# A change to a kernel

A Trainium2 kernel in raw Bass. Each change is traced through the code before it is run; then its result is given, and at the end why.

## The inputs

From the reference program:

~~~python
kernel_name = 'mk_perceiver_d2_seqx_r4_52f1ef'
~~~

The reference program's inputs, by name, type and shape:

~~~text
x: float32 [8, 64, 256]
ctx_1024: float32 [8, 1024, 256]
mask_BxSxS2_bk0: bool [8, 64, 1024]
L0_xattn_Wq: float32 [256, 256]
L0_xattn_Wkv: float32 [512, 256]
L0_xattn_Wo: float32 [256, 256]
L0_xattn_nbias: float32 [1]
L0_attn_W_B: float32 [256, 256]
L0_attn_b_B: float32 [256]
L0_attn_W_C: float32 [256, 256]
L0_attn_b_C: float32 [256]
L0_attn_W_dt1: float32 [256, 64]
L0_attn_b_dt1: float32 [64]
L0_attn_W_dt2: float32 [64, 256]
L0_attn_b_dt2: float32 [256]
L0_attn_omega_base: float32 [256]
L0_attn_D: float32 [256]
L0_attn_W_out: float32 [256, 256]
L0_attn_b_out: float32 [256]
L0_ffn_q_w: float32 [256, 256]
L0_ffn_q_b: float32 [256]
L0_ffn_k_w: float32 [256, 128]
L0_ffn_k_b: float32 [128]
L0_ffn_v_w: float32 [256, 128]
L0_ffn_v_b: float32 [128]
L0_ffn_o_w: float32 [256, 256]
L0_ffn_o_b: float32 [256]
L0_ffn_router_w: float32 [256, 8]
L0_ffn_router_b: float32 [8]
L0_ffn_w1: float32 [8, 256, 512]
L0_ffn_b1: float32 [8, 512]
L0_ffn_w2: float32 [8, 512, 256]
L0_ffn_b2: float32 [8, 256]
L1_xattn_w_q: float32 [256, 1024]
L1_xattn_w_k: float32 [256, 1024]
L1_xattn_w_v: float32 [256, 1024]
L1_xattn_w_o: float32 [1024, 256]
L1_attn_Wq: float32 [256, 512]
L1_attn_bq: float32 [512]
L1_attn_Wk: float32 [256, 512]
L1_attn_bk: float32 [512]
L1_attn_Wv: float32 [256, 512]
L1_attn_bv: float32 [512]
L1_attn_Wo: float32 [512, 256]
L1_attn_bo: float32 [256]
L1_attn_alpha: float32 [8, 64]
L1_attn_aug_param: float32 [1, 8, 64]
L1_attn_ln_scale: float32 [256]
L1_attn_ln_bias: float32 [256]
L1_ffn_Wg: float32 [256, 8]
L1_ffn_bg: float32 [8]
L1_ffn_W1: float32 [8, 256, 1024]
L1_ffn_b1: float32 [8, 1024]
L1_ffn_W2: float32 [8, 1024, 256]
L1_ffn_b2: float32 [8, 256]
~~~

## The kernel

This version passes the check below. Parts that the changes do not touch are left out, as marked.

~~~python
import concourse.bass as bass
from concourse import mybir
from contextlib import ExitStack
F32 = mybir.dt.float32
F32R = mybir.dt.float32r
BF16 = mybir.dt.bfloat16
U8 = mybir.dt.uint8
ALU = mybir.AluOpType
ACT = mybir.ActivationFunctionType
AX = mybir.AxisListType.X
P = 128
B, T, D = 8, 64, 256
NT = B * T
TT = NT // P
DC = D // P
S = 1024
KT = S // P
E = 8
# ... lines 19 to 35 left out
    def step(ins, wait=True):
# ... lines 37 to 41 left out
class Core:
    def __init__(self, nc, ctx):
        self.nc, self.ctx, self.sems = nc, ctx, []
        self.x = self.sb("resid", [P, TT, D])
        self.xn = self.sb("xn", [P, TT, D])
# ... lines 47 to 65 left out
    def warm(self, bank, count):
        for _ in range(count):
            self.nc.tensor.matmul(self.bank(bank)[:, 0:P], self.ident[:], self.ident[:], start=True, stop=True)
    def bank(self, i):
        return self.ps[i // 2][:, 512 * (i % 2):512 * (i % 2) + 512]
class Norm:
    def __init__(self, core, tag):
# ... lines 73 to 75 left out
        self.xn = core.sem(tag + "_xn_ready")
# ... lines 77 to 84 left out
    def vector_norm(self, eng, step, src, dst, eps, ready, first=0):
# ... lines 86 to 89 left out
        for j in range(TT):
            nc.vector.tensor_scalar(dst[:, j, :], src[:, j, :], c.meanvar[:, j, 0:1], c.rstd[:, j:j + 1],
                                    ALU.subtract, ALU.mult).then_inc(ready, 1)
# ... lines 93 to 99 left out
    def vector(self, eng, step, first=0):
        c, nc = self.c, self.c.nc
        self.vector_norm(eng, step, c.x, c.xn, LN_EPS, self.xn, first)
# ... lines 103 to 121 left out
    def tensor(self, eng, warm=12, between=0):
        c, nc = self.c, self.c.nc
        c.warm(7, warm)
        self.tensor_turn(eng)
        c.warm(7, between)
        eng.wait_ge(self.xnT, DC)
    def tensor_turn(self, eng):
        c, nc = self.c, self.c.nc
        for j in range(TT):
            eng.wait_ge(self.xn, j + 1)
            for k in range(DC):
                last = nc.tensor.transpose(c.bank(k)[:, j * P:(j + 1) * P], c.xn[:, j, k * P:(k + 1) * P],
                                           c.ident[:])
            last.then_inc(self.xnT_psum, 1)
def product3(nc, out, a, b, start, stop, skip=False):
    for n, (i, j) in enumerate(((0, 0), (0, 1), (1, 0))):
        last = nc.tensor.matmul(out, a[i], b[j], start=start and n == 0, stop=stop and n == 2,
                                skip_group_check=skip)
    return last
def xattn0(core, x_d, ctxT_d, maskT_d, wqT_d, wkvT_d, woT_d, nbias_d):
# ... lines 142 to 145 left out
    NU, NP = 4, 4
# ... lines 147 to 149 left out
    with ExitStack() as ctx:
# ... lines 151 to 173 left out
        pr = sb("pr", [P, NP, H * T])
# ... lines 175 to 244 left out
        def _(act):
# ... lines 246 to 281 left out
            def squares(n):
                act.wait_ge(u_ready, n + 1)
                if n >= NP:
                    act.wait_ge(pv, n - NP + 1)
                A.activation(pr[:, n % NP, :], u[:, n % NU, :], ACT.Square, bias=nb[:],
# ... lines 287 to 337 left out
        def _(dve):
            V = nc.vector
            step = stepper(dve, dve_step)
            def remainder_first(h, c):
                half = slice(512 * h, 512 * h + 512)
                dve.wait_ge(hi_ready, DC * h + c + 1)
                V.tensor_tensor(ctx_lo[0][:, c, half], ctxT[:, c, half], ctx_hi[0][:, c, half].bitcast(F32),
                                ALU.subtract).then_inc(lo_ready, 1)
            def remainder_weights(i):
                cols = slice(D * i, D * i + D)
                dve.wait_ge(w_hi, i + 1)
                V.tensor_tensor(wkv_lo[:, :, cols], wkv[:, :, cols], wkv_hi[:, :, cols].bitcast(F32), ALU.subtract
                                ).then_inc(w_lo, 1)
            def remainder(b, c):
                dve.wait_ge(hi_ready, split_count(b, c))
                V.tensor_tensor(ctx_lo[b % 2][:, c, :], ctxT[:, c, :], ctx_hi[b % 2][:, c, :].bitcast(F32),
                                ALU.subtract).then_inc(lo_ready, 1)
# ... lines 355 to 390 left out
            norm.vector_norm(dve, step, x, core.xn, LN_EPS, norm.xn)
# ... lines 392 to 418 left out
        def _(pe):
# ... lines 420 to 460 left out
            def outputs(n):
                b, k = n // KT, n % KT
                bank = core.bank(6 + b % 2)
                prob = pr[:, n % NP, :].rearrange("p (r c g t) -> p r c g t", r=RT, c=DC, g=2)
# ... lines 465 to 471 left out
                for c in range(DC):
                    for g in range(2):
                        col = T * (2 * c + g)
                        for j in range(4):
                            last = t.matmul(bank[32 * j:32 * j + 32, col:col + T], v[b % 2][:, k, 8 * c + 2 * j + g, :],
                                            prob[:, j, c, g, :], start=k == 0 and c == 0 and g == 0,
                                            stop=k == KT - 1, skip_group_check=True)
# ... lines 479 to 494 left out
            core.warm(7, 15)
# ... lines 496 to 532 left out
            core.warm(0, 7)
            project(TT - 1)
def log1p_factors():
# ... lines 536 to 542 left out
    pairs += [(-(p + q) / 2, -((p - q) / 2) ** 2) for p, q in zip(real[::2], real[1::2])]
    return float(poly.coef[-1]), pairs
def memory0(core, a):
# ... lines 546 to 550 left out
    with ExitStack() as ctx:
# ... lines 552 to 581 left out
        x, xn, xnT = core.x, core.xn, core.xnT
# ... lines 583 to 598 left out
        def _(pool):
# ... lines 600 to 615 left out
            pool.wait_ge(norm.xn, TT)
            step(g.tensor_tensor(base[:], xn[:], bc(skip[:], 1, TT), ALU.mult))
# ... lines 618 to 647 left out
        def _(dve):
# ... lines 649 to 660 left out
            def reduce(h):
                dve.wait_ge(phi_psum, h + 1)
                step(V.tensor_scalar(part(turns, h), sums(2, h), MAGIC, None, ALU.add))
                V.scalar_tensor_tensor(part(below, h), part(turns, h), MAGIC, sums(2, h), ALU.subtract, ALU.subtract
# ... lines 665 to 682 left out
            for h in range(HALVES):
                dve.wait_ge(b_psum, h + 1)
                step(V.tensor_tensor(part(content, h), sums(4, h), part(xn, h), ALU.mult), h == 1)
# ... lines 686 to 702 left out
        def _(pe):
# ... lines 704 to 706 left out
            def bias(bank, i):
                t.matmul(core.bank(bank), share[:], bc(rows[:, i, :], 1, 2), start=True,
                         stop=False, skip_group_check=True)
            def project(first, lhsT, w, j):
                for c in range(DC):
                    last = t.matmul(tile(first, j), lhsT[:, c, j * P:(j + 1) * P], w[:, c, :], start=False,
                                    stop=c == DC - 1, skip_group_check=True)
# ... lines 714 to 724 left out
            core.warm(7, 3)
# ... lines 726 to 775 left out
class Gate:
# ... lines 777 to 798 left out
    def vector(self, dve, step):
        V = self.c.nc.vector
# ... lines 801 to 807 left out
        V.tensor_tensor(p[:], p[:], bc(self.mx[:], 2, E), ALU.subtract).then_inc(self.shifted, 1)
# ... lines 809 to 842 left out
class Experts:
    LAG, RH, RG = 2, 4, 4
    def __init__(self, core, ctx, tag, gate, hidden, func, in_ready, in_count):
# ... lines 846 to 849 left out
        NF, HF = self.NF, self.NF // 2
# ... lines 851 to 895 left out
    def low(self, pool, e, i):
        raw, (hi, lo) = self.parts()[i]
        pool.wait_ge(self.hi[i], e + 1)
        self.c.nc.gpsimd.tensor_tensor(lo[:], raw[:], hi[:].bitcast(F32), ALU.subtract).then_inc(self.lo[i], 1)
# ... lines 900 to 912 left out
    def high(self, act, e, i):
        raw, (hi, _) = self.parts()[i]
        NF, HF = self.NF, self.HF
# ... lines 916 to 922 left out
    def scalar(self, act, inT):
        A, NF = self.c.nc.scalar, self.NF
# ... lines 925 to 946 left out
    def vector(self, dve, step, inT):
        V, x = self.c.nc.vector, self.c.x
        def low(e, f):
            dve.wait_ge(self.h_hi, self.NF * e + f + 1)
            V.tensor_tensor(self.hp[1][:, f % self.RG, :], self.h[:, f % self.RH, :],
                            self.hp[0][:, f % self.RG, :].bitcast(F32), ALU.subtract).then_inc(self.h_lo, 1)
# ... lines 953 to 965 left out
        V.tensor_tensor(self.inp[1][:], inT[:], self.inp[0][:].bitcast(F32), ALU.subtract).then_inc(self.in_lo, 1)
# ... lines 967 to 1034 left out
class Mixture:
    def __init__(self, core, ctx, tag, top, hidden, func, scale, in_ready, weights):
# ... lines 1037 to 1039 left out
        self.experts = Experts(core, ctx, tag, self.gate, hidden, func, in_ready, DC)
        self.pool_step, self.dve_step = core.sem(tag + "_pool_step"), core.sem(tag + "_dve_step")
    def prepare_sync(self, sp):
        self.gate.sync(sp, self.rw, self.rb)
        self.experts.sync_first(sp, self.w1, self.b1, self.w2, self.b2)
    def prepare_gpsimd(self, pool):
        self.gate.gpsimd(stepper(pool, self.pool_step))
        self.experts.gpsimd_first(pool)
    def prepare_scalar(self, act):
        self.experts.scalar_first(act)
    def run(self, inT, norm, finished):
        with self.c.nc.Block() as block:
            @block.sync
            def _(sp):
                self.experts.sync(sp, self.w1, self.w2)
            @block.gpsimd
            def _(pool):
                self.c.nc.clear_and_free_semaphores(finished)
                self.experts.gpsimd(pool)
            @block.scalar
            def _(act):
                if norm:
                    norm.scalar(act)
                self.experts.scalar(act, inT)
            @block.vector
            def _(dve):
# ... lines 1066 to 1068 left out
                self.experts.vector(dve, step, inT)
            @block.tensor
            def _(pe):
# ... lines 1072 to 1074 left out
                self.experts.tensor(pe)
                self.c.warm(0, 5)
def ffn0(core, a):
# ... lines 1078 to 1084 left out
    with ExitStack() as ctx:
# ... lines 1086 to 1091 left out
        x, xn, xnT = core.x, core.xn, core.xnT
        with ExitStack() as inner:
# ... lines 1094 to 1128 left out
            def _(pool):
# ... lines 1130 to 1144 left out
                pool.wait_ge(norm.xn, TT)
                g.tensor_tensor(x[:], x[:], xn[:], ALU.add).then_inc(x_hs, 1)
                mixture.prepare_gpsimd(pool)
            @block.scalar
            def _(act):
# ... lines 1150 to 1191 left out
                for j in range(TT):
# ... lines 1193 to 1197 left out
                    mixture.experts.high(act, 0, (0, 2, 1, 3)[j])
# ... lines 1199 to 1202 left out
            def _(dve):
# ... lines 1204 to 1208 left out
                def shifted(j):
# ... lines 1210 to 1212 left out
                    V.tensor_tensor(pr[:, j, :, :], sp, bc(mx[:, j, :], 2, T), ALU.subtract
# ... lines 1214 to 1323 left out
def xattn1(core, a, finished, early):
# ... lines 1325 to 1327 left out
    NG = HP // 2
    x, xn, xnT = core.x, core.xn, core.xnT
    with ExitStack() as ctx:
# ... lines 1331 to 1341 left out
        pr = [xn[:].rearrange("p j d -> p (j d)"), xnT[:].rearrange("p c n -> p (c n)")]
# ... lines 1343 to 1358 left out
        def dve_queries(dve, b, half):
            cols = slice(HALF * P * half, HALF * P * (half + 1))
            dve.wait_ge(qb_hi, 2 * b + half + 3)
            nc.vector.tensor_tensor(qb[1][:, :, cols], queries_of(b, half), qb[0][:, :, cols].bitcast(F32),
                                    ALU.subtract).then_inc(qb_lo, 1)
        def pool_features(pool, b):
            hi, lo = cT[b % 2]
            for i in range(4):
                c, cols = i // 2, slice(S // 2 * (i % 2), S // 2 * (i % 2 + 1))
                pool.wait_ge(t_hi, 2 * b + c + 1)
                nc.gpsimd.tensor_tensor(lo[:, c, cols], rawT[:, c, cols], hi[:, c, cols].bitcast(F32),
                                        ALU.subtract).then_inc(t_lo, 1)
# ... lines 1371 to 1401 left out
        with ExitStack() as inner:
# ... lines 1403 to 1491 left out
            def _(pool):
                nc.clear_and_free_semaphores(finished)
                for i in range(4):
                    pool.wait_ge(wk_hi, i + 1)
                    ps = slice(2 * i, 2 * i + 2)
                    nc.gpsimd.tensor_tensor(wk2[1][:, ps, :], wk[:, ps, :], wk2[0][:, ps, :].bitcast(F32),
                                            ALU.subtract).then_inc(wk_lo, 1)
                pool_features(pool, 0)
                early.gpsimd()
                def keys(b, c):
                    for i in range(2):
                        ks, cols = slice(KM // 2 * i, KM // 2 * (i + 1)), slice(c * P, c * P + P)
                        pool.wait_ge(n_hi, 2 * b + c + 1)
                        nc.gpsimd.tensor_tensor(cN[1][:, ks, cols], raw[:, ks, cols], cN[0][:, ks, cols].bitcast(F32),
                                                ALU.subtract).then_inc(n_lo, 1)
# ... lines 1507 to 1515 left out
                nc.gpsimd.tensor_tensor(wo2[1], wo, wo2[0].bitcast(F32), ALU.subtract).then_inc(wo_lo, 1)
# ... lines 1517 to 1629 left out
            def _(dve):
# ... lines 1631 to 1636 left out
                def low(n):
                    dve.wait_ge(hi_ready, n + 1)
                    nc.vector.tensor_tensor(moved(pT_lo, n), moved(pT_lo, n).bitcast(F32), moved(pT_hi, n).bitcast(F32),
                                            ALU.subtract).then_inc(lo_dve, 1)
                def rest(p):
                    dve.wait_ge(oT_act, p + 1)
                    nc.vector.tensor_tensor(o2[1][:, p % 4, :], core.bank(p % 4), o2[0][:, p % 4, :].bitcast(F32), ALU.subtract
                                            ).then_inc(oT_dve, 1)
                def query(p):
                    dve.wait_ge(q_hi, p + 1)
                    nc.vector.tensor_tensor(q2[1][p // 4][:, p % 4, :], core.bank(2 + p % 2),
                                            q2[0][p // 4][:, p % 4, :].bitcast(F32), ALU.subtract).then_inc(q_lo, 1)
# ... lines 1649 to 1652 left out
                def first_queries(i):
                    dve.wait_ge(qb_hi, i + 1)
                    nc.vector.tensor_tensor(qb[1][:, :, quarter(i)], qc[:, :, 0, quarter(i)],
                                            qb[0][:, :, quarter(i)].bitcast(F32), ALU.subtract).then_inc(qb_lo, 1)
# ... lines 1657 to 1717 left out
            def _(pe):
# ... lines 1719 to 1831 left out
                core.warm(0, 5)
def attn1(core, a, mixture, finished):
# ... lines 1834 to 1838 left out
    x, xn, xnT = core.x, core.xn, core.xnT
    with ExitStack() as ctx:
# ... lines 1841 to 1886 left out
        def _(pool):
# ... lines 1888 to 1909 left out
            pool.wait_ge(norm.xn, TT)
# ... lines 1911 to 1938 left out
        def _(dve):
# ... lines 1940 to 1953 left out
            V.tensor_tensor(at[:], lg, bc(mx[:], 2, H), ALU.subtract).then_inc(shifted, 1)
# ... lines 1955 to 1976 left out
            for j in range(TT):
                step(V.scalar_tensor_tensor(y[:, j, :], Y(j), core.meanvar[:, j, 0:1], lns[:], ALU.subtract, ALU.mult),
# ... lines 1979 to 1990 left out
        def _(pe):
# ... lines 1992 to 2003 left out
            pe.wait_ge(k_in, 16)
            pe.wait_ge(const, 4)
            def sums(c):
                pe.wait_ge(prod_ready, c + 1)
                for j in range(TT):
                    last = t.matmul(core.bank(0)[:, j * H:(j + 1) * H], prod[:, c, j * P:(j + 1) * P], sel[:, c, :],
                                    start=c == j == 0, stop=c == HC - 1, skip_group_check=True)
                return last
            def row(c):
                pe.wait_ge(atT_ready, 1)
                t.matmul(core.bank(2 + c), selT[:, c, :], atT[:], start=True, stop=True).then_inc(row_psum, 1)
            for c in range(HC):
                project(wk, 4, k_psum, prod_ready, c, c + 1)
                if c >= 1:
                    sums(c - 1)
            sums(HC - 1).then_inc(s_psum, 1)
            pe.wait_ge(v_in, 16)
            project(wv, 6, v_psum, v_ready, 0, 1)
            pe.wait_ge(at_ready, 1)
            for j in range(TT):
                last = t.transpose(core.bank(1)[0:H, j * P:(j + 1) * P], at[:, j, :], core.ident[:])
            last.then_inc(atT_psum, 1)
            project(wv, 6, v_psum, v_ready, 1, 2)
            row(0)
            row(1)
            project(wv, 6, v_psum, v_ready, 2, 3)
            row(2)
            project(wv, 6, v_psum, v_ready, 3, 4)
            row(3)
            pe.wait_ge(o_in, 16)
            pe.wait_ge(end_in, 48)
            pe.wait_ge(v_ready, HC)
            for j in range(TT):
                t.matmul(Y(j), share[:], bo[:], start=True, stop=False, skip_group_check=True)
            for c in range(HC):
                if c < HC - 1:
                    pe.wait_ge(o_ready, c + 1)
                else:
                    pe.wait_ge(last_ready, 1)
                for j in range(TT):
                    last = t.matmul(Y(j), prod[:, c, j * P:(j + 1) * P], wo[:, c, :], start=False, stop=c == HC - 1,
                                    skip_group_check=True)
                    if c == HC - 1:
                        last.then_inc(y_psum, 1)
            core.warm(2, 18)
            for j in range(TT):
                pe.wait_ge(x_out, j + 1)
# ... lines 2051 to 2056 stand in the diff
    def __init__(self, core, tag, w1_d):
        self.c, self.w1_d = core, w1_d
        self.w1 = core.sb(tag + "_w1_0", [P, DC, 8 * P])
        self.zero = core.sb(tag + "_zero", [P, D])
        self.y_rows = core.nc.dram_tensor(tag + "_y_rows", (self.SLOTS, D), F32).ap()
        self.x_rows = core.nc.dram_tensor(tag + "_x_rows", (self.SLOTS, D), F32).ap()
        sem = lambda name: core.sem(tag + "_" + name)
        self.w1_in, self.zeroed, self.zero_out = sem("w1_0_in"), sem("zeroed"), sem("zero_out")
    def gpsimd(self):
        self.c.nc.gpsimd.memset(self.zero[:], 0.0).then_inc(self.zeroed, 1)
    def sync(self, sp):
        sp.dma_start(self.w1[:], self.w1_d[0, :, :].rearrange("(c p) f -> p c f", p=P)).then_inc(self.w1_in, 16)
        sp.wait_ge(self.zeroed, 1)
        first = self.SLOTS - self.DIRECT * P
        sp.dma_start(self.y_rows[first:, :].rearrange("(i p) d -> p i d", p=P),
                     bc(self.zero[:], 1, self.DIRECT)).then_inc(self.zero_out, 16)
        sp.dma_start(self.x_rows[4 * P:, :].rearrange("(i p) d -> p i d", p=P),
                     bc(self.zero[:], 1, self.SLOTS // P - 4)).then_inc(self.zero_out, 16)
    ZEROS = 32
class Routed:
    RING = 8
    EARLY = 6
    BS = 64
    def __init__(self, core, ctx, tag, weights, norm, out_d, early):
        self.c, self.tag, self.norm, self.out_d, self.early = core, tag, norm, out_d, early
        self.rw_d, self.rb_d, self.w1_d, self.b1_d, self.w2_d, self.b2_d = weights
        self.F = 8 * P
        self.NF = self.F // P
        self.EXTRA = (NT - 1) // self.BS
        self.NB = E + self.EXTRA
        self.NP = (self.NB + 1) // 2
        self.NG = (self.NP + 1) // 2
        sb = lambda name, shape, dt=F32: core.sb(tag + name, shape, dt, ctx)
        self.w1 = [early.w1] + [sb(f"_w1_{i}", [P, DC, self.F]) for i in range(1, self.EARLY)]
        self.w2 = [sb(f"_w2_{i}", [P, self.NF, D]) for i in range(self.EARLY)]
        self.b1 = [sb(f"_b1_{i}", [P, self.F]) for i in range(self.EARLY // 2 - 1)]
        self.rw, self.rb = sb("_gate_w", [P, DC, E]), sb("_gate_b", [P, E])
        self.slots = sb("_slots", [P, 4 * P])
        self.rows = sb("_rows", [P, self.NP])
        self.order, self.first = sb("_order", [P, E]), sb("_first", [P, E])
        self.steps, self.index = sb("_steps", [P, self.EXTRA]), sb("_index", [P, self.EXTRA])
        self.tri, self.one = sb("_tri", [P, P], BF16), sb("_one", [P, P], BF16)
        self.eye, self.ones = sb("_eye", [P, P], BF16), sb("_ones", [P, P])
        sem = lambda name: core.sem(tag + "_" + name)
        self.gate_in, self.b_in, self.const = sem("gate_in"), sem("b_in"), sem("const")
        self.pool_step = sem("pool_step")
        self.w1_in = [early.w1_in] + [sem(f"w1_{i}_in") for i in range(1, self.RING)]
        self.w2_in = [sem(f"w2_{i}_in") for i in range(self.RING)]
        self.b1_in = [sem(f"b1_{i}_in") for i in range(self.RING // 2)]
    def load_w1(self, sp, k, e):
        one = slice(e, e + 1) if isinstance(e, int) else bass.ds(e, 1)
        i = k % self.RING
        sp.dma_start(self.w1[i][:], self.w1_d[one, :, :].rearrange("o (c p) f -> (o p) c f", p=P)
                     ).then_inc(self.w1_in[i], 16)
    def load_w2(self, sp, k, e):
        one = slice(e, e + 1) if isinstance(e, int) else bass.ds(e, 1)
        i = k % self.RING
        sp.dma_start(self.w2[i][:], self.w2_d[one, :, :].rearrange("o (f p) d -> (o p) f d", p=P)
                     ).then_inc(self.w2_in[i], 16)
    def load_b1(self, sp, k, e):
        one = slice(e, e + 1) if isinstance(e, int) else bass.ds(e, 1)
        p, first = k // 2, self.BS * (k % 2)
        i = p % (self.RING // 2)
        if k == self.NB - 1:
            for half in range(2):
                cols = slice(self.F // 2 * half, self.F // 2 * (half + 1))
                sp.dma_start(self.b1[i][self.BS * half:self.BS * (half + 1), 0:self.F // 2],
                             self.b1_d[one, cols].rearrange("o f -> (o f)").partition_broadcast(self.BS)
                             ).then_inc(self.b1_in[i], 16)
            return
        sp.dma_start(self.b1[i][first:first + self.BS, :],
                     self.b1_d[one, :].rearrange("o f -> (o f)").partition_broadcast(self.BS)
                     ).then_inc(self.b1_in[i], 16)
    def blocks(self, p):
        return [k for k in (2 * p, 2 * p + 1) if k < self.NB]
    def prepare_sync(self, sp):
        sp.dma_start(self.rw[:], self.rw_d.rearrange("(c p) e -> p c e", p=P)).then_inc(self.gate_in, 16)
        sp.dma_start(self.rb[:], self.rb_d.partition_broadcast(P)).then_inc(self.gate_in, 16)
        for k in range(self.EARLY):
            if k > 0:
                self.load_w1(sp, k, k)
            if k < self.EARLY - 2:
                self.load_b1(sp, k, k)
            self.load_w2(sp, k, k)
    CONSTANTS = 10
    def prepare_gpsimd(self, pool):
# ... lines 2143 to 2146 left out
        step(g.iota(self.rows[:], [[P, self.NP]], base=0, channel_multiplier=1, **exact))
# ... lines 2148 to 2159 left out
        last = self.NP - 1
# ... lines 2161 to 2163 left out
    def run(self):
        core, nc, norm, tag = self.c, self.c.nc, self.norm, self.tag
        x, xn, xnT = core.x, core.xn, core.xnT
        NP, NG, NF, RING, EXTRA, BS = self.NP, self.NG, self.NF, self.RING, self.EXTRA, self.BS
        NCH = 2 * NP - 1
        RP = RING // 2
        alone = lambda p: p == NP - 1
        steps = lambda p: [n for n in (2 * p, 2 * p + 1) if n < NCH]
        with ExitStack() as ctx:
            sb = lambda name, shape, dt=F32: core.sb(tag + name, shape, dt, ctx)
            sem = lambda name: core.sem(tag + "_" + name)
            late = range(self.EARLY, RING)
            self.w1 += [sb(f"_w1_{i}", [P, DC, self.F]) for i in late]
            self.w2 += [sb(f"_w2_{i}", [P, NF, D]) for i in late]
            self.b1 += [sb(f"_b1_{i}", [P, self.F]) for i in range(len(self.b1), RP)]
            self.b2 = sb("_b2", [E, D])
            xs = [sb("_x_" + n, [P, TT, D], F32R) for n in ("hi", "lo")]
            lg, ex = sb("_lg", [P, TT, E]), sb("_ex", [P, TT, E])
            mx, sm, top = sb("_mx", [P, TT]), sb("_sm", [P, TT]), sb("_top", [P, TT])
            cand, best = sb("_cand", [P, TT, E]), sb("_best", [P, TT])
            mine = sb("_mine", [P, TT, E], BF16)
            mineT = sb("_mineT", [E, NT])
            more, extra = sb("_more", [P, E, EXTRA]), sb("_extra", [P, E])
            last_x, first_x, jump = sb("_last_x", [P, E]), sb("_first_x", [P, E]), sb("_jump", [P, E])
            over, place = sb("_over", [P, TT, E]), sb("_place", [P, TT])
            slot = sb("_slot", [P, TT])
            before, owner = sb("_before", [P, EXTRA, E]), sb("_owner", [P, EXTRA])
            expert = sb("_expert", [P, EXTRA], mybir.dt.int32)
            perm = [sb(f"_perm{i}", [P, TT, 2 * P], F32R) for i in range(2)]
            permT = [sb(f"_permT{i}", [P, NT], F32R) for i in range(2)]
            diag, slotrow = sb("_diag", [P, TT, P]), sb("_slotrow", [P, NT])
            xg = [sb(f"_xg{i}", [P, DC, 2 * P]) for i in range(2)]
            h = [sb(f"_h{i}", [P, 4 * P]) for i in range(2)]
            hT = [sb(f"_hT{i}", [P, 4, P]) for i in range(2)]
            y = [[sb(f"_y{i}_{n}", [P, D], F32R) for n in ("hi", "lo")] for i in range(2)]
            whole = [xnT[:, i, 0:D] for i in range(2)]
            back, place32 = xn, sb("_place32", [P, TT], mybir.dt.uint32)
            early, VIA = self.early, NP - self.early.DIRECT
            place_ready, y_out, y_back = sem("place_ready"), [sem("y_out_even"), sem("y_out_odd")], [sem(f"y_back_{i}") for i in range(2)]
            xr = [xnT[:, :, D:NT], sb("_xr", [P, 2, D])[:]]
            x_put, x_in = sem("x_put"), [sem(f"x_in_{i}") for i in range(2)]
            dve_step = sem("dve_step")
            shift = sb("_shift", [P, TT])
            shift_ready, colsum, totals = sem("shift_ready"), sem("colsum"), sem("totals")
            xs_hi, xs_lo = sem("xs_hi"), sem("xs_lo")
            logits, shifted, exped, mine_ready = sem("logits"), sem("shifted"), sem("exped"), sem("mine_ready")
            counts, mineT_psum, mineT_ready = sem("counts"), sem("mineT_psum"), sem("mineT_ready")
            expert_ready, diag_ready = sem("expert_ready"), sem("diag_ready")
            row_psum, row_ready = sem("row_psum"), sem("row_ready")
            perm_ready, permT_ready = sem("perm_ready"), sem("permT_ready")
            g_psum, xg_ready, h_psum, h_biased = sem("g_psum"), sem("xg_ready"), sem("h_psum"), sem("h_biased")
            h_ready, hT_psum, hT_ready, y_psum = sem("h_ready"), sem("hT_psum"), sem("hT_ready"), sem("y_psum")
            y_hi, y_lo, placed = sem("y_hi"), sem("y_lo"), sem("placed")
            x_out, stored, x_via = sem("x_out"), sem("stored"), sem("x_via")
            gather_bank, y_bank, route_bank, sums_bank = core.bank(0), core.bank(1), core.bank(7), core.bank(3)
            h_bank = lambda n: core.bank(2 + n % 2)
            hT_bank = lambda n: core.bank(4 if n % 2 == 0 else 7)
            acc = lambda j: core.bank(5 + j // 2)[:, D * (j % 2):D * (j % 2) + D]
# ... lines 2222 to 2237 stand in the diff
                        self.load_w1(sp, k, k)
                    self.load_b1(sp, k, k)
                    if k >= self.EARLY:
# ... lines 2241 to 2248 stand in the diff
                    sp.dma_start(rows[:, 2 * i:2 * i + 2, :], x[:, 2 * i:2 * i + 2, :]).then_inc(stored, 16)
                sp.wait_ge(stored, 32)
            @block.gpsimd
# ... lines 2252 to 2259 stand in the diff
                for j in range(TT):
                    g.indirect_dma_start(early.x_rows, rows(j), xn[:, j, :], None).then_inc(x_put, 16)
                pool.wait_ge(x_put, 16 * TT)
                pool.wait_ge(g_psum, 1)
                for i in range(2):
                    g.dma_start(xr[i], early.x_rows[2 * P * (i + 2):2 * P * (i + 3), :].rearrange("(i p) d -> p i d", p=P)
                                ).then_inc(x_in[i], 16)
                for p in range(VIA):
                    pool.wait_ge(y_hi, p + 1)
                    g.dma_start(early.y_rows[P * p:P * p + P, :], whole[p % 2]).then_inc(y_out[p % 2], 16)
                for i in range(2):
                    pool.wait_ge(y_out[i], 16 * VIA // 2)
                pool.wait_ge(xs_lo, 1)
                for j in range(TT):
                    g.indirect_dma_start(back[:, j, :], None, early.y_rows, rows(j)).then_inc(y_back[j // 2], 16)
            @block.scalar
            def _(act):
                A = nc.scalar
                act.wait_ge(norm.xnT_psum, TT)
                A.copy(xnT[:, 0, :], core.bank(4)).then_inc(norm.xnT, 1)
                norm.scalar_std(act)
                A.copy(xnT[:, 1, :], core.bank(5)).then_inc(norm.xnT, 1)
                act.wait_ge(shift_ready, 1)
                for j in range(TT):
                    A.activation(xn[:, j, :], x[:, j, :], ACT.Identity, bias=shift[:, j:j + 1],
                                 scale=core.rstd[:, j:j + 1]).then_inc(norm.xn, 1)
                act.wait_ge(norm.xn, TT)
                A.copy(xs[0][:], xn[:]).then_inc(xs_hi, 1)
                act.wait_ge(shifted, 1)
                A.activation(ex[:], lg[:], ACT.Exp).then_inc(exped, 1)
                act.wait_ge(mineT_psum, 1)
                A.copy(mineT[:], y_bank[0:E, :]).then_inc(mineT_ready, 1)
                act.wait_ge(row_psum, 1)
                A.copy(slotrow[:], route_bank).then_inc(row_ready, 1)
                def turned(n):
                    act.wait_ge(hT_psum, n + 1)
                    if n >= 2:
                        act.wait_ge(y_psum, n - 1)
                    A.copy(hT[n % 2][:], hT_bank(n).rearrange("p (f n) -> p f n", f=4)).then_inc(hT_ready, 1)
                def high(p):
                    act.wait_ge(y_psum, min(2 * p + 2, NCH))
                    if p < VIA:
                        if p >= 2:
                            act.wait_ge(y_out[p % 2], 16 * (p // 2))
                        A.copy(whole[p % 2], y_bank[:, 0:D]).then_inc(y_hi, 1)
                        return
                    if p >= VIA + 2:
                        act.wait_ge(placed, p - VIA - 1)
                    A.copy(y[p % 2][0][:], y_bank[:, 0:D]).then_inc(y_hi, 1)
                for p in range(NP):
# ... lines 2310 to 2316 left out
                high(NP - 1)
            @block.vector
            def _(dve):
# ... lines 2320 to 2322 left out
                norm.vector_stats(step, x, TT)
                mean = core.meanvar[:, :, 0]
                V.tensor_scalar(core.vareps[:], core.meanvar[:, :, 1], LN_EPS, None, ALU.add).then_inc(norm.var, 1)
                dve.wait_ge(colsum, 1)
                step(V.tensor_tensor(over[:], bc(sums_bank[:, 0:E], 1, TT), bc(mean, 2, E), ALU.mult))
                norm.vector_rstd(dve, step)
                V.scalar_tensor_tensor(shift[:], mean, -1.0, core.rstd[:], ALU.mult, ALU.mult).then_inc(shift_ready, 1)
                dve.wait_ge(self.const, self.CONSTANTS)
                dve.wait_ge(self.gate_in, 32)
                dve.wait_ge(logits, 1)
                step(V.tensor_tensor(lg[:], by_expert(slice(0, TT * E)), over[:], ALU.subtract))
                step(V.tensor_tensor(lg[:], lg[:], bc(core.rstd[:], 2, E), ALU.mult))
                step(V.tensor_tensor(lg[:], lg[:], bc(self.rb[:], 1, TT), ALU.add))
                step(V.reduce_max(mx[:], lg[:], AX))
                V.tensor_tensor(lg[:], lg[:], bc(mx[:], 2, E), ALU.subtract).then_inc(shifted, 1)
                dve.wait_ge(shifted, 1)
                step(V.scalar_tensor_tensor(cand[:], lg[:], 0.0, bc(self.order[:], 1, TT), ALU.is_ge, ALU.mult))
                step(V.tensor_reduce(best[:], cand[:], AX, ALU.min))
                V.tensor_tensor(mine[:], bc(self.order[:], 1, TT), bc(best[:], 2, E),
                                ALU.is_equal).then_inc(mine_ready, 1)
                dve.wait_ge(totals, 1)
                rank, total = by_expert(slice(32, 64)), sums_bank[:, E:2 * E]
                step(V.tensor_tensor(more[:], bc(total, 2, EXTRA), bc(self.steps[:], 1, E), ALU.is_gt))
                step(V.reduce_sum(extra[:], more[:], AX))
                step(V.tensor_tensor_scan(last_x[:], self.ones[:, 0:E], extra[:], 0.0, ALU.mult, ALU.add))
                step(V.tensor_tensor(first_x[:], last_x[:], extra[:], ALU.subtract))
                step(V.scalar_tensor_tensor(jump[:], first_x[:], float(BS), self.first[:], ALU.mult, ALU.add))
                dve.wait_ge(counts, 1)
                step(V.scalar_tensor_tensor(over[:], rank, float(BS), bc(jump[:], 1, TT), ALU.is_ge, ALU.mult))
                step(V.tensor_tensor(over[:], over[:], rank, ALU.add))
                dve.wait_ge(mine_ready, 1)
                step(V.tensor_tensor(over[:], over[:], mine[:], ALU.mult))
                step(V.reduce_sum(place[:], over[:], AX))
                step(V.tensor_scalar(best[:], best[:], float(BS), float(E * BS), ALU.mult, ALU.add))
                step(V.tensor_tensor(slot[:], best[:], place[:], ALU.add))
                def gathered(g):
                    dve.wait_ge(g_psum, g + 1)
                    if g >= 2:
                        dve.wait_ge(h_psum, 4 * (g - 1))
                    V.tensor_copy(xg[g % 2][:], gather_bank.rearrange("p (c n) -> p c n", c=DC)).then_inc(xg_ready, 1)
                def scatter_map(k):
                    if k >= VIA + 2:
                        dve.wait_ge(placed, k - VIA - 1)
                    V.tensor_scalar(permT[k % 2][:], slotrow[:], self.rows[:, k:k + 1], None,
                                    ALU.is_equal).then_inc(permT_ready, 1)
                def gather_map(g):
                    for j in range(TT):
# ... lines 2370 to 2375 stand in the diff
                V.tensor_copy(place32[:], slot[:]).then_inc(place_ready, 1)
                step(V.tensor_tensor(before[:], bc(last_x[:], 1, EXTRA), bc(self.index[:], 2, E), ALU.is_le))
                step(V.reduce_sum(owner[:], before[:], AX))
                V.tensor_scalar(expert[:], owner[:], float(E - 1), None, ALU.min).then_inc(expert_ready, 1)
                dve.wait_ge(exped, 1)
                step(V.reduce_sum(sm[:], ex[:], AX), False)
                step(V.reduce_max(top[:], ex[:], AX))
                step(V.reciprocal(sm[:], sm[:]))
                step(V.tensor_tensor(top[:], top[:], sm[:], ALU.mult))
                gathered(0)
                gather_map(1)
                dve.wait_ge(row_ready, 1)
                for k in range(VIA, NP):
                    scatter_map(k)
                def biased(n):
                    p, i = n // 2, n % 2
                    dve.wait_ge(h_psum, n + 1)
                    if i == 0:
                        dve.wait_ge(self.b1_in[p % RP], 32 * (p // RP) + 32)
                    if n >= 2:
                        dve.wait_ge(hT_psum, n - 1)
                    V.tensor_tensor(h[n % 2][:], h_bank(n), self.b1[p % RP][:, 4 * P * i:4 * P * i + 4 * P], ALU.add
                                    ).then_inc(h_biased, 1)
                def low(p):
                    dve.wait_ge(y_hi, p + 1)
                    V.tensor_tensor(y[p % 2][1][:], y_bank[:, 0:D], y[p % 2][0][:].bitcast(F32), ALU.subtract
                                    ).then_inc(y_lo, 1)
                for p in range(NP):
                    for n in steps(p):
                        biased(n)
                    if p > VIA:
                        low(p - 1)
                    if p % 2 == 0 and p // 2 + 1 < NG:
                        gathered(p // 2 + 1)
                low(NP - 1)
                for j in range(TT):
                    if j % 2 == 0:
                        dve.wait_ge(y_back[j // 2], 32)
                    V.scalar_tensor_tensor(x[:, j, :], back[:, j, :], top[:, j:j + 1], x[:, j, :], ALU.mult,
                                           ALU.add).then_inc(x_via, 1)
                dve.wait_ge(x_via, TT)
                dve.wait_ge(placed, NP - VIA)
                for j in range(TT):
                    V.scalar_tensor_tensor(x[:, j, :], acc(j), top[:, j:j + 1], x[:, j, :], ALU.mult,
                                           ALU.add).then_inc(x_out, 1)
            @block.tensor
            def _(pe):
                t = nc.tensor
                pe.wait_ge(self.gate_in, 32)
                pe.wait_ge(self.const, self.CONSTANTS)
                for c in range(DC):
                    last = t.matmul(sums_bank[:, 0:E], self.ones[:], self.rw[:, c, :], start=c == 0,
                                    stop=c == DC - 1)
                last.then_inc(colsum, 1)
                core.warm(2, 2)
                for c in range(DC):
                    pe.wait_ge(norm.xnT, c + 1)
                    for j in range(TT):
# ... lines 2434 to 2440 stand in the diff
                                    stop=i == TT - 1)
                last.then_inc(totals, 1)
                for j in range(TT):
                    for i in range(j + 1):
                        last = t.matmul(route_bank[:, 32 + j * E:32 + (j + 1) * E], self.tri[:] if i == j else self.one[:],
                                 mine[:, i, :], start=i == 0, stop=i == j)
                        if i == j == TT - 1:
                            last.then_inc(counts, 1)
# ... lines 2449 to 2465 stand in the diff
                    pe.wait_ge(xg_ready, g)
                    for c in range(DC):
                        for i in range(2):
                            last = t.transpose(gather_bank[:, 2 * P * c + P * i:2 * P * c + P * i + P],
                                               xr[g - 2][:, i, c * P:(c + 1) * P], core.ident[:])
                    last.then_inc(g_psum, 1)
                def hidden(n):
                    p, i = n // 2, n % 2
                    if i == 0:
                        pe.wait_ge(xg_ready, p // 2 + 1)
                        for k in self.blocks(p):
                            pe.wait_ge(self.w1_in[k % RING], 16 * (k // RING) + 16)
                    if n >= 2:
                        pe.wait_ge(h_biased, n - 1)
                    for c in range(DC):
                        for side in range(2):
                            k, part = (2 * p, side) if alone(p) else (2 * p + side, i)
                            first, at = P * (p % 2) + BS * (k % 2), BS * side
                            last = t.matmul(h_bank(n)[at:at + BS, :], xg[(p // 2) % 2][:, c, first:first + BS],
                                            self.w1[k % RING][:, c, 4 * P * part:4 * P * part + 4 * P], start=c == 0,
                                            stop=c == DC - 1)
                    last.then_inc(h_psum, 1)
                def turn(n):
                    pe.wait_ge(h_ready, n + 1)
                    if n == 1:
                        pe.wait_ge(row_ready, 1)
                    if n >= 2:
                        pe.wait_ge(hT_ready, n - 1)
                    for f in range(4):
                        last = t.transpose(hT_bank(n)[:, P * f:P * f + P], h[n % 2][:, f * P:(f + 1) * P], core.ident[:])
                    last.then_inc(hT_psum, 1)
                def output(n):
                    p, i = n // 2, n % 2
                    pe.wait_ge(hT_ready, n + 1)
                    if i == 0:
                        for k in self.blocks(p):
                            pe.wait_ge(self.w2_in[k % RING], 16 * (k // RING) + 16)
                        if 1 <= p <= VIA:
                            pe.wait_ge(y_hi, p)
                        if p > VIA:
                            pe.wait_ge(y_lo, p - VIA)
                    for f in range(4):
                        for side in range(2):
                            k, part = (2 * p, side) if alone(p) else (2 * p + side, i)
                            at = BS * side
                            last = t.matmul(y_bank[at:at + BS, 0:D], hT[n % 2][:, f, at:at + BS],
                                            self.w2[k % RING][:, 4 * part + f, :], start=i == 0 and f == 0,
                                            stop=(i == 1 or alone(p)) and f == 3)
                    last.then_inc(y_psum, 1)
                def scatter(k):
                    pe.wait_ge(permT_ready, k - VIA + 1)
                    pe.wait_ge(y_lo, k - VIA + 1)
                    for j in range(TT):
                        for i in range(2):
                            last = t.matmul(acc(j), permT[k % 2][:, j * P:(j + 1) * P], y[k % 2][i][:],
# ... lines 2521 to 2527 stand in the diff
                    last = t.matmul(route_bank[:, j * P:(j + 1) * P], self.ones[:], diag[:, j, :], start=True, stop=True)
                last.then_inc(row_psum, 1)
                for p in range(NP):
                    for n in steps(p):
                        hidden(n)
                    if p == 0:
                        gather(1)
                    else:
                        for n in steps(p - 1):
                            output(n)
                    for n in steps(p):
                        turn(n)
                    if p > VIA:
                        scatter(p - 1)
                    if p >= 2 and p % 2 == 0 and p // 2 + 1 < NG:
                        gather_rows(p // 2 + 1)
                for n in steps(NP - 1):
                    output(n)
                pe.wait_ge(mineT_ready, 1)
                pe.wait_ge(self.b_in, 16)
                for j in range(TT):
                    t.matmul(acc(j), mineT[:, j * P:(j + 1) * P], self.b2[:], start=False, stop=False,
                             skip_group_check=True)
                scatter(NP - 1)
def attn1_ffn1(core, a, out, early, finished):
    with ExitStack() as ctx:
        norm = Norm(core, "j")
        mixture = Routed(core, ctx, "k", [a["L1_ffn_" + n] for n in ("Wg", "bg", "W1", "b1", "W2", "b2")], norm, out,
                         early)
        attn1(core, a, mixture, finished)
        mixture.run()
def program(nc, a, out):
    with ExitStack() as ctx:
        core = Core(nc, ctx)
        xattn0(core, a["x"], a["ctxT"], a["maskT"], a["L0_xattn_Wq"], a["L0_xattn_Wkv"], a["L0_xattn_Wo"],
               a["L0_xattn_nbias"])
        memory0(core, a)
        ffn0(core, a)
        finished = core.retire_sems()
        early = Ahead(core, "k", a["L1_ffn_W1"])
        xattn1(core, a, finished, early)
        kept = (early.w1_in, early.zeroed, early.zero_out)
        finished = [s for s in core.retire_sems() if s not in kept]
        attn1_ffn1(core, a, out, early, finished)
def layout(inputs):
    import numpy as np
    a = {k: np.asarray(v) for k, v in inputs.items()}
# ... lines 2575 to 2600 left out
~~~

## The check

Each version is built for the chip and then run in the instruction-level simulator with its race detector on. The run must end, and the outputs must be finite and agree with the reference within bounds. A version can fail by a data race, a semaphore race, a deadlock, NaN or inf, wrong values, a read of memory that it has not written, or a refusal by the build. The simulator fills memory that was never written with NaN and refuses most reads of bytes that still belong to an earlier tile. The race detector takes semaphore waits and drains, with what follows from them, as order. Queue order serves between TensorE's matmuls and transposes, except in the row-tile case below; on another engine it does not order a compute instruction's write after an earlier compute instruction's read, whatever the distance. It also counts as data races, when nothing orders them, two engines on one PSUM bank and 32-partition quadrant, reads included; two matmuls from different row tiles of one tiling mode into one bank and quadrant; and two Pool instructions in which different Q7 cores both read or both write the same 16 partitions, the cores being counted from each operand's start partition. A wait on an engine's compute instruction covers its earlier compute instructions. Most reads of SBUF or PSUM bytes last written under another tensor's name are refused, padding included.

## Change 1, to the kernel above

~~~diff
--- before.py
+++ after.py
@@ -2051,6 +2051,7 @@
                 for k in range(DC):
                     last = t.transpose(core.bank(4 + k)[:, j * P:(j + 1) * P], x[:, j, k * P:(k + 1) * P], core.ident[:])
                 last.then_inc(mixture.norm.xnT_psum, 1)
+                core.warm(2, 2)
 class Ahead:
     SLOTS = 8 * P
     DIRECT = 2
@@ -2222,16 +2223,18 @@
             block = ctx.enter_context(nc.Block())
             @block.sync
             def _(sp):
-                def reload(p, experts):
+                def reload_w1(p):
                     sp.wait_ge(h_psum, 2 * (p - RP + 1))
-                    for k, e in zip(self.blocks(p), experts):
-                        self.load_w1(sp, k, e)
+                    for k in self.blocks(p):
+                        self.load_w1(sp, k, chosen[k - E])
+                def reload_b1(p):
                     sp.wait_ge(h_biased, 2 * (p - RP + 1))
-                    for k, e in zip(self.blocks(p), experts):
-                        self.load_b1(sp, k, e)
+                    for k in self.blocks(p):
+                        self.load_b1(sp, k, chosen[k - E])
+                def reload_w2(p):
                     sp.wait_ge(y_psum, 2 * (p - RP + 1))
-                    for k, e in zip(self.blocks(p), experts):
-                        self.load_w2(sp, k, e)
+                    for k in self.blocks(p):
+                        self.load_w2(sp, k, chosen[k - E])
                 sp.dma_start(self.b2[:], self.b2_d).then_inc(self.b_in, 16)
                 for k in range(self.EARLY - 2, RING):
                     if k >= self.EARLY:
@@ -2241,8 +2244,13 @@
                         self.load_w2(sp, k, k)
                 sp.wait_ge(expert_ready, 1)
                 chosen = [sp.value_load(expert[0:1, i:i + 1], min_val=0, max_val=E - 1) for i in range(EXTRA)]
-                for p in range(E // 2, NP):
-                    reload(p, chosen[2 * p - E:2 * p - E + 2])
+                reload_w1(E // 2)
+                reload_b1(E // 2)
+                for p in range(E // 2 + 1, NP):
+                    reload_w1(p)
+                    reload_w2(p - 1)
+                    reload_b1(p)
+                reload_w2(NP - 1)
                 rows = self.out_d.rearrange("(j p) d -> p j d", p=P)
                 for i in range(2):
                     sp.wait_ge(x_out, 2 * i + 2)
@@ -2252,8 +2260,6 @@
             def _(pool):
                 g = nc.gpsimd
                 rows = lambda j: bass.IndirectOffsetOnAxis(ap=place32[:, j:j + 1], axis=0)
-                pool.wait_ge(xs_hi, 1)
-                g.tensor_tensor(xs[1][:], xn[:], xs[0][:].bitcast(F32), ALU.subtract).then_inc(xs_lo, 1)
                 pool.wait_ge(place_ready, 1)
                 pool.wait_ge(early.zero_out, early.ZEROS)
                 pool.wait_ge(norm.xn, TT)
@@ -2370,6 +2376,8 @@
                         V.tensor_scalar(perm[g][:, j, :], self.slots[:, 2 * P * g:2 * P * g + 2 * P],
                                         slot[:, j:j + 1], None, ALU.is_equal).then_inc(perm_ready, 1)
                 gather_map(0)
+                dve.wait_ge(xs_hi, 1)
+                V.tensor_tensor(xs[1][:], xn[:], xs[0][:].bitcast(F32), ALU.subtract).then_inc(xs_lo, 1)
                 for j in range(TT):
                     V.tensor_scalar(diag[:, j, :], core.ident[:], slot[:, j:j + 1], None,
                                     ALU.mult).then_inc(diag_ready, 1)
@@ -2434,7 +2442,7 @@
                         last = t.matmul(route_bank[:, j * E:(j + 1) * E], xnT[:, c, j * P:(j + 1) * P],
                                         self.rw[:, c, :], start=c == j == 0, stop=c == DC - 1, skip_group_check=True)
                 last.then_inc(logits, 1)
-                core.warm(2, 6)
+                core.warm(2, 10)
                 pe.wait_ge(mine_ready, 1)
                 for i in range(TT):
                     last = t.matmul(sums_bank[:, E:2 * E], self.one[:], mine[:, i, :], start=i == 0,
@@ -2449,17 +2457,20 @@
                 for j in range(TT):
                     last = t.matmul(y_bank[0:E, j * P:(j + 1) * P], mine[:, j, :], self.eye[:], start=True, stop=True)
                 last.then_inc(mineT_psum, 1)
-                core.warm(2, 14)
+                core.warm(2, 11)
                 def gather(g):
                     pe.wait_ge(perm_ready, TT * (g + 1))
                     if g >= 1:
                         pe.wait_ge(xg_ready, g)
-                    for c in range(DC):
-                        for j in range(TT):
-                            for i in range(2):
+                    for i in range(2):
+                        if i == 1:
+                            pe.wait_ge(xs_lo, 1)
+                        for c in range(DC):
+                            for j in range(TT):
                                 last = t.matmul(gather_bank[:, 2 * P * c:2 * P * c + 2 * P],
                                                 xs[i][:, j, c * P:(c + 1) * P], perm[g][:, j, :],
-                                                start=j == 0 and i == 0, stop=j == TT - 1 and i == 1)
+                                                start=i == c == j == 0, stop=j == TT - 1 and i == 1,
+                                                skip_group_check=True)
                     last.then_inc(g_psum, 1)
                 def gather_rows(g):
                     pe.wait_ge(x_in[g - 2], 16)
@@ -2521,7 +2532,7 @@
                                             start=k == VIA and i == 0 and j % 2 == 0, stop=k == NP - 1 and i == 1,
                                             skip_group_check=True)
                     last.then_inc(placed, 1)
-                pe.wait_ge(xs_lo, 1)
+                pe.wait_ge(xs_hi, 1)
                 gather(0)
                 pe.wait_ge(diag_ready, TT)
                 for j in range(TT):
~~~

### Trace

1. Hunks in diff order.
- End of the `attn1` tensor block: `core.warm(2, 2)` after each `j`'s transposes, touching bank 2, columns 0:128.
- `reload` becomes `reload_w1`, `reload_b1`, `reload_w2`: semaphores `h_psum`, `h_biased`, `y_psum`; rings `w1`, `b1`, `w2`; index `chosen[k - E]`.
- Call order of those helpers on the sync queue.
- Pool loses `pool.wait_ge(xs_hi, 1)` and the `xs[1]` subtract that increments `xs_lo`.
- Vector gains both, between `gather_map(0)` and the `diag` loop.
- Tensor warm counts go 6 to 10 and 14 to 11, bank 2.
- `gather`: `i` outermost, `xs_lo` wait at `i == 1`, one `start` for bank 0, `skip_group_check=True`.
- The wait in front of `gather(0)` goes from `xs_lo` to `xs_hi`.

2. Constants: `TT=4`, `DC=2`, `BS=64`, `EXTRA = 511 // 64 = 7`, `NB=15`, `NP=8`, `NG=4`, `RING=8`, `RP=4`, `NCH=15`, `VIA = 8 - 2 = 6`.

3. Warm in `attn1`. Could bank 2 still be read there? Row 0 went to bank 2, and its product is consumed before the output matmuls: the tensor engine waits `o_ready` and `last_ready`. After that, `core.warm(2, 18)` already overwrites columns 0:128 of bank 2, so no value needed later lies there. The transposes in between write banks 4 and 5. `core.ident` is only read. The next block's tensor stream begins with bank 3 and then warms bank 2 itself. Closed by the `last_ready` wait.

4. Reload indices. For p=4, blocks are 8 and 9, with `chosen[0]`, `chosen[1]`; for p=7 only block 14, with `chosen[6]`, the last of 7. The old slice gave the same entries. Thresholds: `2 * (p - RP + 1)` is 2, 4, 6, 8 for p=4..7. For p=4, `h_psum >= 2` means `hidden(0)` and `hidden(1)` are finished, the only readers of w1 slots 0 and 1. For p=7, 8 covers `hidden(6)` and `hidden(7)`, slot 6. `h_biased` covers the vector reads of `b1[p % 4]`, and `y_psum` covers the reads of the w2 slots by `output`. Each overwrite has its own reader's wait, so splitting them loses no order.

5. Can one increment meet a wait meant for another? For `w1_in[0]`, the first load brings 16 and the reload 32; the reload starts only after `h_psum >= 2`, which follows the tensor wait for 16. For `b1_in[3]`, the first pair brings 32, and the reload of block 14 issues two halves and brings 64, after `h_biased >= 8`; the vector wait in `biased(14)` is `32 * 1 + 32 = 64`. For `w2_in`, the reload follows the `y_psum` increment, itself behind the first wait. The Trainium skill's DMA page requires the full count before data is taken as landed; these waits all ask for full counts.

6. Does the new sync order stall for ever? It is w1(4), b1(4), w1(5), w2(4), b1(5), w1(6), w2(5), b1(6), w1(7), w2(6), b1(7), w2(7). The waits are h_psum 2, h_biased 2, h_psum 4, y_psum 2, h_biased 4, h_psum 6, y_psum 4, h_biased 6, h_psum 8, y_psum 6, h_biased 8, y_psum 8. Tensor trips p=0..3 use only blocks 0 to 7, and reach h_psum 8 and outputs 0 to 5, so y_psum 6. Biased 0 to 7 use first loads. So everything up to b1(7) is released without any reload. The last, y_psum 8, needs outputs 6 and 7, made in trip p=4 after `hidden(8)` and `hidden(9)`, which need w1(4), first in the order. `hidden(14)` needs w1(7), released earlier. Outputs 8 and 9 need w2(4), issued before y_psum 4 is demanded. No cycle. The result stores still come last.

7. Pool without its subtract. The waits that went with it: `xs_hi`. What relied on it? The indirect writes read `xn` and keep their own `pool.wait_ge(norm.xn, TT)`. The gather into `back`, which is `xn`, is behind `pool.wait_ge(xs_lo, 1)`. That semaphore now comes from the vector instruction, which reads `xn` and itself waited on `xs_hi`, so the scalar copy's read of `xn` is covered too; the outgoing DMA reads are covered by `x_put` 64. So overwriting `xn` remains ordered after all three readers.

8. New vector subtract. It reads `xn` (four scalar activations) and `xs[0]` (scalar copy). `dve.wait_ge(xs_hi, 1)` sees the copy finished, and the copy followed `act.wait_ge(norm.xn, TT)`. Both inputs are therefore written and ordered. Operands are SBUF from partition 0, F32 inputs and an F32R result, the dtypes already used for `y[..][1]`. Nobody else writes `xs[1]`. The mixed-quadrant hazard does not apply, since both inputs start in the same quadrant. Its neighbours: `gather_map(0)` writes `perm[0]`, and the `diag` operations read `ident` and `slot`; neither touches `xs` or `xn`. `slot` was made visible by its `step`.

9. Does that wait close a cycle? Scalar reaches `xs_hi` after `xnT_psum`, the `norm` deviation, `shift_ready` and `norm.xn`. Vector gave `norm.var` and `shift_ready` long before `gather_map(0)`. Scalar's waits on `mineT_psum` and `row_psum` come after `xs_hi`. So vector proceeds, raises `xs_lo`, then `diag_ready` and `place_ready`. Pool waits on `place_ready` first, and nothing vector needs up to there comes from pool in this block.

10. Warm counts. Bank 2 is `h_bank(0)`, first read after `h_psum 1`. `hidden(0)` starts with `start=c == 0`, replacing warm values. `rank` lies in bank 7, `total` in bank 3, `mineT` in bank 1; no conflict with bank 2.

11. `gather` on bank 0. Order: i=0, c=0, j=0..3 into columns 0:256; c=1, j=0..3 into 256:512; then i=1 the same way. The chained comparison `i == c == j == 0` holds for the very first matmul alone. Is c=1 then added onto old data? The Trainium skill's PSUM page says the first matmul clears the written-bits of the whole 2 KiB bank over the quadrants it writes; the output has 128 rows, so all four. At i=0, c=1, j=0 the bits at 256:512 are clear, so it overwrites, and j=1..3 add. At i=1 all bits are set and all add. Retaining the old per-c start would have harmed interleaved groups; this form does not. Sum per c: high plus low over four j, unchanged. `skip_group_check=True` goes with the shared bank, and the last matmul carries `g_psum`.

12. Inputs of `gather`. Before the high pass stands `pe.wait_ge(xs_hi, 1)`; before the low pass, `pe.wait_ge(xs_lo, 1)`; before both, `perm_ready >= 4`. For g=1: `perm_ready >= 8`, and `xg_ready >= 1`, so vector's copy of bank 0 is finished before the start matmul clears it. `xs` persists, with no later writer.

13. Did the earlier `xs_lo` wait order something else on the tensor queue? The `route_bank` rewrite for `row_psum` waits `diag_ready >= 4`, behind vector's reads of `rank` in bank 7. `y_bank` rewriting comes after `hT_ready`, whose scalar copies follow the `mineT` copy on that same queue, and a wait on an engine's compute instruction covers its earlier compute instructions. `xr[0]` overwrites `xnT` columns behind `g_psum`, which follows the logits matmuls. Nothing depended on the moved wait.

14. Weighing. No fault was met. The riskiest new access is the vector read of `xn` against the later DMA gather into `back`; it is closed by `pool.wait_ge(xs_lo, 1)`. The next riskiest is the single-start bank 0 accumulation, closed by the bank-wide clear and overwrite on clear bits. The forecast is that the version passes.

Verdict before the run: it passes the check (chance of passing: 93 in 100).

### Result

The version passed the check.

## Why change 1 passed

A near version failed with a data race:

~~~text
RaceCondition: Single-core race (core 0)
READ(k_x_hi) without proper synchronization with prior op WRITE(k_x_hi) which is Activation instruction #607, but this READ is only synchronized with Activation instructions through #602.
Prior Instruction I-10734 : ACT TensorCopy wait:S[j_xn_ready]>=4 out=[dt.float32r@k_x_hi_set:[[1024, 128], [1, 1024]]] in=[dt.float32@xn_set:[[1024, 128], [1, 1024]]]  update:S[k_xs_hi]++1
[cut]
~~~

From that version to this one:

~~~diff
--- before.py
+++ after.py
@@ -2533,4 +2533,5 @@
                                             skip_group_check=True)
                     last.then_inc(placed, 1)
+                pe.wait_ge(xs_hi, 1)
                 gather(0)
                 pe.wait_ge(diag_ready, TT)
~~~

The easiest place to break is the first high-part matmul of `gather(0)`, which reads `xs[0]`. Before the change, `pe.wait_ge(xs_lo, 1)` covered both parts: Pool raised `xs_lo` only after waiting on `xs_hi`.

The change moves the `xs_lo` wait inside `gather`, to `i == 1`, so the four `j` of each `c` in the high pass run before it. The other wait at the head, `perm_ready >= 4`, does not help: `gather_map(0)` runs before `dve.wait_ge(xs_hi, 1)` on the vector queue. Only `pe.wait_ge(xs_hi, 1)` in front of `gather(0)` orders the read after `A.copy(xs[0][:], xn[:]).then_inc(xs_hi, 1)`.

The near version lacks exactly that line. Its message names the write of `k_x_hi` by Activation #607, which waits on `j_xn_ready` and updates `k_xs_hi`, and a read synchronized only through #602. The message does not name the reader; it is likely the first matmul of `gather(0)`. The deciding rule, that semaphore waits and what follows from them make the order, comes from the check's text and agrees with the message.

The single `start` in bank 0 holds by the PSUM page of the Trainium skill: it clears the whole bank's bits, so the second column half overwrites and then adds.

On a chip. No chip run of this version is shown, and a pass in the simulator leaves that open.

The trace in hindsight. The forecast was right. Step 12 decided it: "Before the high pass stands `pe.wait_ge(xs_hi, 1)`; before the low pass, `pe.wait_ge(xs_lo, 1)`". Step 14 ranked the vector read of `xn` and the shared-bank accumulation as riskiest, while the near version broke at the read of `xs[0]`, which step 12 had closed. Step 3 rests partly on left-out lines, those raising `o_ready` and `last_ready` and the bank of `Y(j)`; step 10 rests on the left-out `by_expert` for placing `rank` in bank 7. The pass settles, in the simulator, the reload order of step 6 and the single start of step 11.

To carry over. When a wait on a derived value is moved later so that part of the work can start early, check that the early part has its own wait on the producer of what it reads, since the old wait may have covered that producer only through a chain.
